# A change to a kernel

A Trainium2 kernel in raw Bass. Each change is traced through the code before it is run; then its result is given, and at the end why.

## The inputs

From the reference program:

~~~python
kernel_name = 'mk_sandwich_d1_jaxref_r8_afa092'
_drawn_inputs = setup_inputs
def setup_inputs(seed: int=0):
    np.random.seed(seed)
    _w = jnp.asarray
    def _L0_attn_setup():
        import jax, jax.numpy as jnp
        import numpy as np
        B, S, E, H = (4, 512, 128, 16)
        D = E // H
        def _phi(x):
            return jax.nn.elu(x) + 1.0
        key = jax.random.key(seed)
        k1, k2, k3 = jax.random.split(key, 3)
        x = jax.random.normal(k1, (B, S, E), dtype=jnp.float32)
        W_qkv = jax.random.normal(k2, (E, 3 * E), dtype=jnp.float32) * E ** (-0.5)
        b_qkv = jnp.zeros((3 * E,), dtype=jnp.float32)
        W_proj = jax.random.normal(k3, (E, E), dtype=jnp.float32) * E ** (-0.5)
        b_proj = jnp.zeros((E,), dtype=jnp.float32)
        return {'x': x, 'W_qkv': W_qkv, 'b_qkv': b_qkv, 'W_proj': W_proj, 'b_proj': b_proj}
    _L0_attn_in = _L0_attn_setup()
    def _L0_ffn_setup():
        import jax, jax.numpy as jnp
        import numpy as np
        EPS = 1e-05
        LN_EPS = 1e-05
        NUM_EXPERTS = 8
        TOP_K = 2
        HIDDEN = 128
        INTER = 256
        def _swiglu(x, wg, wu, wd):
            return jax.nn.silu(x @ wg) * (x @ wu) @ wd
        key = jax.random.key(seed)
        ks = jax.random.split(key, 10)
        B, S, H, I, E = (8, 512, HIDDEN, INTER, NUM_EXPERTS)
        std_h = 1.0 / np.sqrt(H)
        std_i = 1.0 / np.sqrt(I)
        return {'x': jax.random.normal(ks[0], (B, S, H), dtype=jnp.float32), 'ln_scale': jnp.ones((H,), dtype=jnp.float32), 'ln_bias': jnp.zeros((H,), dtype=jnp.float32), 'gate_w': jax.random.normal(ks[1], (E, H), dtype=jnp.float32) * 0.01, 'Wg': jax.random.normal(ks[2], (E, H, I), dtype=jnp.float32) * std_h, 'Wu': jax.random.normal(ks[3], (E, H, I), dtype=jnp.float32) * std_h, 'Wd': jax.random.normal(ks[4], (E, I, H), dtype=jnp.float32) * std_i, 'sWg': jax.random.normal(ks[5], (H, I), dtype=jnp.float32) * std_h, 'sWu': jax.random.normal(ks[6], (H, I), dtype=jnp.float32) * std_h, 'sWd': jax.random.normal(ks[7], (I, H), dtype=jnp.float32) * std_i}
    _L0_ffn_in = _L0_ffn_setup()
    _d = {'L0_attn_x': _L0_attn_in['x'], 'L0_attn_W_qkv': _L0_attn_in['W_qkv'], 'L0_attn_b_qkv': _L0_attn_in['b_qkv'], 'L0_attn_W_proj': _L0_attn_in['W_proj'], 'L0_attn_b_proj': _L0_attn_in['b_proj'], 'L0_ffn_ln_scale': _L0_ffn_in['ln_scale'], 'L0_ffn_ln_bias': _L0_ffn_in['ln_bias'], 'L0_ffn_gate_w': _L0_ffn_in['gate_w'], 'L0_ffn_Wg': _L0_ffn_in['Wg'], 'L0_ffn_Wu': _L0_ffn_in['Wu'], 'L0_ffn_Wd': _L0_ffn_in['Wd'], 'L0_ffn_sWg': _L0_ffn_in['sWg'], 'L0_ffn_sWu': _L0_ffn_in['sWu'], 'L0_ffn_sWd': _L0_ffn_in['sWd']}
    _x0 = _d['L0_attn_x']
    _d['L0_attn_x'] = jax.random.normal(jax.random.fold_in(jax.random.key(seed), 1), (8, 1024, 128), dtype=_x0.dtype)
    del _x0
    return _d
def setup_inputs(seed=0):
    import zlib
    import numpy as np
    out = dict(_drawn_inputs(seed))
    spreads = {'L0_attn_b_qkv': (0.0, 0.1),
     'L0_attn_b_proj': (0.0, 0.1),
     'L0_ffn_ln_scale': (1.0, 0.2),
     'L0_ffn_ln_bias': (0.0, 0.1)}
    factors = {}
    for name, (base, spread) in spreads.items():
        noise = np.random.default_rng([zlib.crc32(name.encode()), seed]).standard_normal(out[name].shape)
        drawn = base * np.exp(spread * noise) if base else spread * noise
        out[name] = jnp.asarray(drawn.astype(out[name].dtype))
    for name, factor in factors.items():
        out[name] = (out[name] * factor).astype(out[name].dtype)
    return out
~~~

## The kernel

This version passes the check below. Parts that the changes do not touch are left out, as marked.

~~~python
import concourse.bass as bass
from concourse import mybir
from contextlib import ExitStack
P = 128
E = 128
B, S = 8, 1024
NT = S // P
HEADS, D = 16, 8
INTER = 256
IC = INTER // P
NE = 8
TOK = B * S
W = 2 * P
CAP = TOK + W
ROW = E + 16
UNITS = 2 * TOK // W + NE
SLOTS = NE * CAP + NE * W
# ... lines 18 to 29 stand in the diff
LN_EPS = 1e-5
EPS = 1e-5
SHIFT = 17
X_STATS_AT = (16, 18, 19, 21, 22, 24, 25, 27)
# ... lines 34 to 51 left out
KEEP = 2 * NT * E + NT
def program(nc, x, w_qkv, b_qkv, w_proj, b_proj, ln_scale, ln_bias, gate_w, wg, wu, wd, swg, swu, swd, out):
    f32, f32r, bf16, i32 = mybir.dt.float32, mybir.dt.float32r, mybir.dt.bfloat16, mybir.dt.int32
    ALU, ACT, AX = mybir.AluOpType, mybir.ActivationFunctionType, mybir.AxisListType
    ds = bass.ds
    x_v = x.rearrange("b (p t) f -> b p (t f)", t=NT)
    out_v = out.rearrange("b (p t) f -> b p (t f)", t=NT)
    wgu_dram = nc.dram_tensor("wgu_dram", (NE, P, 2, 2 * INTER), f32, kind="Internal").ap()
    slots_dram = nc.dram_tensor("slots_dram", (SLOTS, ROW), f32, kind="Internal").ap()
# ... lines 61 to 63 left out
    with ctx:
        def sb(name, shape, dt=f32):
            return ctx.enter_context(nc.sbuf_tensor(name, shape, dt))
        def pb(name):
            return ctx.enter_context(nc.psum_tensor(name, [P, 512], f32))
        def sem(name):
            return ctx.enter_context(nc.semaphore(name))
# ... lines 71 to 99 left out
        keep = sb("keep", [P, B, KEEP])
# ... lines 101 to 106 left out
        q_e = sb("q_e", [P, 2, 512])
# ... lines 108 to 120 left out
        sum_r, gap_r, mean_r, var_r = (sb(f"{i}_r", [P, 2 * NT]) for i in ("sum", "gap", "mean", "var"))
        ve_a, nt_a, r_a = (sb(f"{i}_a", [P, NT]) for i in ("ve", "nt", "r"))
# ... lines 123 to 125 left out
        ve = sb("ve", [P, 2 * NT])
# ... lines 127 to 142 left out
        esum = sb("esum", [P, NT])
        den = sb("den", [P, NT])
        wden = sb("wden", [P, NT])
        pos = sb("pos", [P, NT, NE])
        slot_f = sb("slot_f", [P, 2 * NT])
# ... lines 148 to 157 stand in the diff
        cnt = sb("cnt", [P, NE])
        tl_i = sb("tl_i", [P, NE], i32)
        tl_s = sb("tl_s", [P, NE], i32)
        tl = sb("tl", [P, NE])
# ... lines 162 to 164 left out
        past = sb("past", [P, UNITS, NE])
        pk_sum = sb("pk_sum", [P, UNITS])
        pk_i = sb("pk_i", [P, UNITS], i32)
        unit_row = sb("unit_row", [P, UNITS], i32)
        unit_e = sb("unit_e", [P, 2 + UNITS])
        unit_ei = sb("unit_ei", [P, UNITS], i32)
        own_terms = sb("own_terms", [P, GROUPS, QU])
        own_f = sb("own_f", [P, GROUPS])
        own_i = sb("own_i", [P, GROUPS], i32)
        before_i = sb("before_i", [P, GROUPS], i32)
        unit_pack = sb("unit_pack", [P, GROUPS], i32)
        unit_ef = sb("unit_ef", [P, UNITS])
        unit_w = sb("unit_w", [P, UNITS], i32)
        pad_f = sb("pad_f", [P, NE])
# ... lines 179 to 185 stand in the diff
        bank_g = [pb("bank_g0"), pb("bank_g1")]
        bank_h = [pb("bank_h0"), pb("bank_h1")]
        ring = [bank_g[0], bank_h[0], bank_g[1], bank_h[1]]
        w_loaded, sw_loaded, ew_loaded = sem("w_loaded"), sem("sw_loaded"), sem("ew_loaded")
# ... lines 190 to 199 left out
        gate_ps, up_ps, y_ps, xbT_ps = sem("gate_ps"), sem("up_ps"), sem("y_ps"), sem("xbT_ps")
        cnt_ps = sem("cnt_ps")
        sgate_ps, sup_ps, sy_ps = sem("sgate_ps"), sem("sup_ps"), sem("sy_ps")
        xnT_sb, q_exp, kv_exp, uT_sb, r_done = sem("xnT_sb"), sem("q_exp"), sem("kv_exp"), sem("uT_sb"), sem("r_done")
        xbT_hi = sem("xbT_hi")
# ... lines 205 to 211 stand in the diff
        dve = sem("dve")
        sp_passed = sem("sp_passed")
        dve_passed, pool_passed = sem("dve_passed"), sem("pool_passed")
        att_sb, pq_sb, pk_sb, kvm_sb = sem("att_sb"), sem("pq_sb"), sem("pk_sb"), sem("kvm_sb")
        x1_done = sem("x1_done")
        r_ready, oh_ready, slots_ready, rc_ready = sem("r_ready"), sem("oh_ready"), sem("slots_ready"), sem("rc_ready")
        hid_sb, xbT_lo, yi_sb = sem("hid_sb"), sem("xbT_lo"), sem("yi_sb")
        w_split = sem("w_split")
        shid_sb = sem("shid_sb")
        pads_ready, table_ready = sem("pads_ready"), sem("table_ready")
# ... lines 222 to 228 stand in the diff
        pair_sum, pair_read = sem("pair_sum"), sem("pair_read")
        def of(b, n, k=0):
            return b * n + k
        def is_int(b):
            return isinstance(b, int)
        def w_unit(i):
            return wgu[0][:, i % WSLOTS * 2:i % WSLOTS * 2 + 2, :]
        def pair(b):
            places = [wgu[1][:, i * NE // 2:(i + 1) * NE // 2, :].bitcast(f32).rearrange("p e n -> p (e n)") for i in range(2)]
            places += [hid_s[:, :, :, :].rearrange("p a c n -> p (a c n)"), pad_rows[:, :, :].rearrange("p e n -> p (e n)")[:, 0:2 * NT * E]]
            return places[b % SLOTS_C].rearrange("p (t c n) -> p t c n", c=2, n=E)
        def late(b):
            return is_int(b) and b >= B - LATE
        def uT_at(b):
            return xnT if is_int(b) and b == B - 1 else uT
        def kept(b, a, z):
            return keep[:, ds(b, 1), a:z].rearrange("p b n -> p (b n)")
        def schedule(step):
            for s in range(B + 2):
                step(s, s % 2)
        def has(b):
            return not is_int(b) or 0 <= b < B
        block = ctx.enter_context(nc.Block())
        @block.sync
        def _(sp):
            def load_x(b):
                if b >= 2:
                    sp.wait_ge(x_loaded[b % 2], 16 * (b // 2))
                sp.dma_start(kept(b, 0, NT * E), x_v[b, :, :]).then_inc(x_loaded[b % 2], 16)
# ... lines 258 to 265 left out
            sp.dma_start(swgu[:, 0:INTER], swg).then_inc(sw_loaded, 16)
            sp.dma_start(swgu[:, INTER:2 * INTER], swu).then_inc(sw_loaded, 16)
            sp.dma_start(swdn[:, :].rearrange("p (c n) -> p c n", c=IC), swd.rearrange("(c p) n -> p c n", p=P)).then_inc(sw_loaded, 16)
            for h in range(2):
                e = slice(h * NE // 2, (h + 1) * NE // 2)
                stage = gu_stage[:, h, :].rearrange("p (e n) -> p e n", e=NE // 2)
                sp.dma_start(stage[:, :, 0:INTER], wg[e, :, :].rearrange("e p n -> p e n")).then_inc(ew_loaded, 16)
                sp.dma_start(stage[:, :, INTER:2 * INTER], wu[e, :, :].rearrange("e p n -> p e n")).then_inc(ew_loaded, 16)
# ... lines 274 to 276 left out
            sp.dma_start(slots_dram[NE * CAP:SLOTS, :].rearrange("(p e) n -> p (e n)", p=P),
                         spare_rows.rearrange("p e n -> p (e n)")).then_inc(spare_in, 16)
            for b in range(2, B):
                if b == 4:
                    sp.wait_ge(spare_in, 16)
                if b == B - 2:
# ... lines 283 to 287 left out
            for e in range(NE):
                row = sp.value_load(pad_i[0:1, e:e + 1], min_val=0, max_val=NE * CAP - W)
                sp.dma_start(slots_dram[ds(row, W), :].rearrange("(p t) n -> p (t n)", t=TILES),
                             pad_rows[:, TILES * e:TILES * e + TILES, :].rearrange("p t n -> p (t n)")).then_inc(pads_in, 16)
            def load_weights(n, i):
                e = sp.value_load(unit_ei[0:1, ds(n, 1)], min_val=0, max_val=NE - 1)
                sp.dma_start(w_unit(i).bitcast(f32).rearrange("p a n -> p (a n)"),
                             wgu_dram[ds(e, 1), :, :, :].rearrange("e p a n -> p (e a n)")).then_inc(w_in[i % WSLOTS], 16)
# ... lines 296 to 302 stand in the diff
                load_weights(i, i)
            sp.wait_ge(pads_in, 16 * NE)
            for lane in lane_out:
                sp.wait_ge(lane, 16 * (2 * NT // LANES) * B)
            for i in range(QU):
                load_unit(i, i)
            with sp.Fori(0, GROUPS - 1) as j:
                for i in range(QU):
                    sp.wait_ge(up_ps, of(j, QU, i + 1))
                    sp.sem_inc(sp_passed, 1)
                    load_weights(j * QU + i + WSLOTS, i)
                    if i % HALF == 0:
                        sp.wait_ge(yi_sb, of(j, 2, i // HALF + 1))
                        sp.sem_inc(sp_passed, 1)
                    load_unit(j * QU + i + QU, i)
            for i in range(QU - WSLOTS):
                sp.wait_ge(up_ps, UNITS - QU + i + 1)
                load_weights(UNITS - QU + i + WSLOTS, i)
            def load_pair(b):
                if b >= SLOTS_C:
# ... lines 323 to 332 stand in the diff
            for b in range(SLOTS_C + 2):
                load_pair(b)
            for b in range(B):
                store(b)
                if b + SLOTS_C + 2 < B:
                    load_pair(b + SLOTS_C + 2)
            sp.wait_ge(stored, 16 * B)
        @block.gpsimd
        def _(pool):
# ... lines 342 to 360 left out
            for i in range(QU):
# ... lines 362 to 378 left out
            pool.sem_inc(spares, 1)
# ... lines 380 to 384 left out
            for stage, (hi, lo) in halves:
                g.tensor_tensor(lo, stage, hi.bitcast(f32), ALU.subtract).then_inc(w_split, 1)
            def scatter(k, par):
                pool.wait_ge(slots_ready, k + 1)
                for i in range(2 * NT):
                    t, c = divmod(i, 2)
                    if i % LANES == 0:
                        if k < B - 1 and (k or i):
                            for lane in lane_out:
                                pool.wait_ge(lane, 16 * (k * (2 * NT // LANES) + i // LANES))
                        pool.sem_inc(pool_passed, 1)
                    g.indirect_dma_start(slots_dram, bass.IndirectOffsetOnAxis(ap=slot_i[par][:, c * NT + t:c * NT + t + 1], axis=0),
                                         u_row[par][:, t, :], None).then_inc(lane_out[i % LANES], 16)
            for k in range(B):
                scatter(k, k % 2)
            def scatter_y(n_, i, half):
                h, k = i // HALF, i % HALF
                if k == 0:
                    pool.wait_ge(yi_sb, half)
                for t in range(TILES):
                    pool.wait_ge(y_sb, TILES * n_ + t + 1)
                    pool.sem_inc(pool_passed, 1)
                    at = TILES * k + t
                    g.indirect_dma_start(routed_dram, bass.IndirectOffsetOnAxis(ap=yi[:, h, at:at + 1], axis=0), yb[h][:, at, :], None).then_inc(y_out[h], 16)
# ... lines 409 to 427 stand in the diff
            pe.wait_ge(consts, 1)
            pe.wait_ge(setup_ps, 1)
            mm(bank_h[0][:, 0:NE], ones[:, :], gate_s[:, :], start=True, stop=True)
            mm(bank_h[0][:, NE:2 * NE], ln_bi_w[:, :], gate_t[:, :], start=True, stop=True).then_inc(setup_ps, 1)
            def attn(k, uses):
                pe.wait_ge(kvm_sb, of(k, 1, 1))
                pe.wait_ge(pq_sb, of(k, 2, 2))
                for i in uses:
# ... lines 436 to 439 left out
                    for h in range(2):
                        t = 2 * i + h
                        last = mm(bank_p[i % 2][:, 256 * h:256 * h + E + HEADS], pqT[:, t * P:(t + 1) * P], kvm[:, :], start=True, stop=True)
                    last.then_inc(attn_ps, 1)
            def transpose_xn(f):
                pe.wait_ge(xn_act, of(f, 1, 1))
                for i in range(2):
# ... lines 447 to 456 left out
                    for t in range(4 * i, 4 * i + 4):
                        last = nc.tensor.transpose(bank_t[i][:, (t % 4) * P:(t % 4 + 1) * P], xn[:, t, :], ident[:, :])
                    last.then_inc(xnT_ps, 1)
            def queries(f):
                for i in range(2):
# ... lines 462 to 465 left out
                    mm(bank_p[i][:, :], wqkv[:, 0:E], xnT[:, i * 512:(i + 1) * 512], start=False, stop=True).then_inc(q_ps, 1)
            def keys_values(f):
                for i in range(4):
# ... lines 469 to 472 left out
                    for h in range(2):
# ... lines 474 to 476 left out
                        last = mm(o, xnT[:, t * P:(t + 1) * P], wqkv[:, E:3 * E], start=False, stop=True)
                    last.then_inc(kv_ps, 1)
                for t in range(NT):
                    if t % 2 == 0:
                        pe.wait_ge(pk_sb, of(f, 4, t // 2 + 1))
                    last = mm(bank_t[0][:, 0:E + 1], pk[:, t, :], v1[:, t, :], start=t == 0, stop=t == NT - 1)
                last.then_inc(sum_ps, 1)
            def shared(m, par, stage):
# ... lines 485 to 487 left out
                first = is_int(m) and m == 0 and half == 0
                def gate_up(c, which):
                    bank = ring[(k + 2 * c + which) % 4]
                    last = mm(bank[:, :], swgu[:, which * INTER + c * P:which * INTER + (c + 1) * P], uT_at(m)[:, half * 512:(half + 1) * 512], start=True, stop=True)
                    last.then_inc(sup_ps if which else sgate_ps, 1)
# ... lines 493 to 506 left out
                if stage in (4, 6):
                    pe.wait_ge(shid_sb, of(m, 4, 2 * half + 2))
                    for t in range(4):
                        for c in range(IC):
                            last = mm(ring[k % 4][:, t * P:(t + 1) * P], hid_s[:, half, c, t * P:(t + 1) * P], swdn[:, c * E:(c + 1) * E], start=c == 0, stop=c == IC - 1)
                    last.then_inc(sy_ps, 1)
            def transpose_u(k, par, uses):
                for i in uses:
# ... lines 515 to 517 left out
                    for t in range(4 * i, 4 * i + 4):
                        last = nc.tensor.transpose(bank_t[1 - i][:, (t % 4) * P:(t % 4 + 1) * P], u_row[par][:, t, 0:E], ident[:, :])
                    last.then_inc(uT_ps, 1)
            def logits(k):
                for t in range(NT):
                    if t % 4 == 0:
                        pe.wait_ge(uT_sb, of(k, 2, t // 4 + 1))
                    last = mm(bank_t[1][:, t * NE:(t + 1) * NE], uT_at(k)[:, t * P:(t + 1) * P], gate_c[:, :], start=True, stop=True)
                last.then_inc(logit_ps, 1)
            def ranks(m):
# ... lines 528 to 533 left out
                mm(o[:, 64:128], ones_bf[:, 0:P], total_bf[:, :].unsqueeze(1).to_broadcast([P, NT, NE]), start=False, stop=True).then_inc(rank_ps, 1)
# ... lines 535 to 559 left out
            def late_stages(a, z):
                for i in range(a, z):
                    shared(B - LATE + i // STAGES, (B - LATE + i // STAGES) % 2, i % STAGES)
                    if i == COUNT_AT:
                        pe.wait_ge(oh_ready, B + 1)
                        mm(bank_t[0][:, 0:NE], ones_bf[:, 0:P], total_bf[:, :], start=True, stop=True).then_inc(cnt_ps, 1)
# ... lines 566 to 572 left out
            pe.wait_ge(sy_sb, 2 * B)
# ... lines 574 to 576 left out
            def load_pack(j):
                pe.reg_load(pack_reg, unit_pack[0:1, ds(j, 1)])
            def group_experts():
                at = {i: 3 * (i if i >= 0 else QU + 2 + i) for i in range(-2, QU)}
                number = pe.snap(pack_reg, min_val=0, max_val=(1 << 3 * (QU + 2)) - 1)
# ... lines 582 to 599 stand in the diff
                pe.wait_ge(hid_sb, n_ + 1)
                if not first:
# ... lines 602 to 628 stand in the diff
            A = nc.scalar.activation
            def xnT_of(f):
                for i in range(2):
                    act.wait_ge(xnT_ps, of(f, 2, i + 1))
                    A(xnT[:, i * 512:(i + 1) * 512], bank_t[i][:, :], ACT.Copy).then_inc(xnT_sb, 1)
            def exps(f):
                for i in range(2):
                    act.wait_ge(q_ps, of(f, 2, i + 1))
                    A(q_e[:, i, :], bank_p[i][:, :], ACT.Exp, bias=minus1[:, 0:1]).then_inc(q_exp, 1)
                for i in range(4):
                    act.wait_ge(kv_ps, of(f, 4, i + 1))
                    o = bank_p[i % 2][:, :].rearrange("p (h n) -> p h n", h=2)
                    A(v1[:, 2 * i:2 * i + 2, 0:E], o[:, :, E:2 * E], ACT.Copy)
                    A(k_e[:, i % 2, :, :], o[:, :, 0:E], ACT.Exp, bias=minus1[:, 0:1]).then_inc(kv_exp, 1)
            def silu_of(n_, i):
                act.wait_ge(gate_ps, n_ + 1)
                A(act_g[:, i, :], bank_g[i][:, :], ACT.Silu).then_inc(silu, 1)
            def u_of(k, par):
                act.wait_ge(norm_done, of(k, 1, 3))
                for t in range(NT // 2, NT):
                    ins = A(u_row[par][:, t, 0:E], kept(k, t * E, (t + 1) * E), ACT.Identity, bias=nb_r[par][:, t:t + 1], scale=r_r[par][:, NT + t:NT + t + 1])
                ins.then_inc(u_act, 1)
            def xn_of(f, par):
                act.wait_ge(norm_done, of(f, 1, 1))
                for t in range(NT):
                    ins = A(xn[:, t, :], kept(f, t * E, (t + 1) * E), ACT.Identity, bias=nb_r[par][:, NT + t:NT + t + 1], scale=r_r[par][:, 2 * NT + t:2 * NT + t + 1])
                ins.then_inc(xn_act, 1)
            def router_exp(m):
                act.wait_ge(r_ready, of(m, 1, 1))
                A(r_exp[:, :, :], r_in[:, :, :], ACT.Exp).then_inc(r_done, 1)
            def uT_of(k, i):
                act.wait_ge(uT_ps, of(k, 2, i + 1))
                A(uT_at(k)[:, i * 512:(i + 1) * 512], bank_t[1 - i][:, :], ACT.Copy).then_inc(uT_sb, 1)
            def step(s, par):
# ... lines 663 to 667 left out
                if is_int(s) and s == B:
# ... lines 669 to 672 left out
                if is_int(k) and k == B - 1:
# ... lines 674 to 689 left out
            def shared(m, par, stage):
                half = 1 if stage in (3, 5, 6) else 0
                k = par * 2 + half
                if stage in (0, 2, 3, 5):
                    c = 1 if stage in (2, 5) else 0
                    act.wait_ge(sgate_ps, of(m, 4, 2 * half + c + 1))
                    if not (is_int(m) and m == 0 and half == 0):
                        act.wait_ge(shid_sb, of(m, 4, 2 * half + c - 1))
                    A(act_s[:, c, :], ring[(k + 2 * c) % 4][:, :], ACT.Silu).then_inc(ssilu, 1)
                if stage in (4, 6):
                    act.wait_ge(sy_ps, of(m, 2, half + 1))
                    A(kept(m, (NT + 4 * half) * E, (NT + 4 * half + 4) * E), ring[k % 4][:, :], ACT.Copy).then_inc(sy_sb, 1)
            def late_stages(a, z):
                for i in range(a, z):
                    shared(B - LATE + i // STAGES, (B - LATE + i // STAGES) % 2, i % STAGES)
            act.wait_ge(setup_ps, 3)
            xn_of(0, 0)
            xnT_of(0)
# ... lines 708 to 714 stand in the diff
                if not first and k == 0:
                    act.wait_ge(y_out[h], j * 16 * NT)
                for t in range(TILES):
                    at = TILES * k + t
# ... lines 719 to 740 stand in the diff
                    for t in range(act_tiles):
                        y = kept(first + h, (NT + t) * E, (NT + t + 1) * E)
                        at = slice(h * NT + t, h * NT + t + 1)
                        ins = A(y, y, ACT.Identity, bias=shift[:, g % 2, at], scale=r_c[:, g % 2, at])
                    ins.then_inc(y_normed, 1)
        @block.vector
        def _(dv):
            v = nc.vector
            base, n = [0], [0]
            def inc(ins):
                n[0] += 1
                ins.then_inc(dve, 1)
                return n[0]
            def wait(k=None):
                dv.wait_ge(dve, base[0] + (n[0] if k is None else k))
# ... lines 756 to 758 left out
            def rsqrt(dst, var, t):
                k = inc(v.tensor_scalar(dst.bitcast(i32), var.bitcast(i32), -0.5, float(0x5f3759df), ALU.mult, ALU.add))
                yield
                for _ in range(3):
                    wait(k)
                    k = inc(v.tensor_tensor(t, dst, dst, ALU.mult))
                    yield
                    wait(k)
                    k = inc(v.scalar_tensor_tensor(out=t, in0=t, scalar=-0.5, in1=var, op0=ALU.mult, op1=ALU.mult))
                    yield
                    wait(k)
# ... lines 770 to 788 stand in the diff
                    if t < NT - 1:
                        yield
                return k
            def moments(st, mean2, sums, gap, var, eps, k):
                wait(k)
                inc(v.scalar_tensor_tensor(out=sums, in0=st[:, :, 2], scalar=eps, in1=st[:, :, 5], op0=ALU.add, op1=ALU.add))
                k = inc(v.tensor_tensor(gap, st[:, :, 1], st[:, :, 4], ALU.subtract))
                yield
                inc(v.tensor_tensor(mean2, st[:, :, 1], st[:, :, 4], ALU.add))
                wait(k)
                k = inc(v.scalar_tensor_tensor(out=gap, in0=gap, scalar=0.25, in1=gap, op0=ALU.mult, op1=ALU.mult))
                yield
                wait(k)
                k = inc(v.scalar_tensor_tensor(out=var, in0=sums, scalar=1.0 / E, in1=gap, op0=ALU.mult, op1=ALU.add))
                yield
                wait(k)
# ... lines 805 to 808 left out
            def weights_setup():
                dv.wait_ge(consts, 1)
                dv.wait_ge(w_loaded, 16 * 7)
                inc(v.tensor_scalar(gate_s[:, :], gate_t[:, :], ln_sc[:, 0:1], None, ALU.mult))
                v.tensor_scalar(ln_bi_w[:, :], ones[:, :], ln_bi[:, 0:1], None, ALU.mult).then_inc(setup_ps, 1)
                c = inc(v.tensor_scalar(bias3[0:3, 0:2 * E], bias3[0:3, 0:2 * E], 1.0, None, ALU.add))
                yield
                for i in range(3):
# ... lines 817 to 820 left out
                    c = inc(v.scalar_tensor_tensor(out=bias_acc[0:3, :], in0=bias_part[0:3, :], scalar=ident[0:3, i:i + 1], in1=bias_acc[0:3, :], op0=ALU.mult, op1=ALU.add))
                    yield
                    if i < 2:
                        c = inc(v.tensor_tensor(bias3[0:3, :], bias3[0:3, :], bias_part[0:3, :], ALU.subtract))
# ... lines 825 to 828 left out
                v.tensor_copy(gate_b[:, :], bank_h[0][:, NE:2 * NE])
                v.scalar_tensor_tensor(out=gate_c[:, :], in0=bank_h[0][:, 0:NE], scalar=-1.0 / E, in1=gate_s[:, :], op0=ALU.mult, op1=ALU.add).then_inc(setup_ps, 1)
                yield
            def phi(f):
                for i in range(2):
                    dv.wait_ge(q_exp, of(f, 2, i + 1))
                    v.scalar_tensor_tensor(out=pqT[:, i * 512:(i + 1) * 512], in0=q_e[:, i, :], scalar=1.0, in1=bank_p[i][:, :],
                                           op0=ALU.min, op1=ALU.max).then_inc(pq_sb, 1)
                    yield
                for i in range(4):
                    dv.wait_ge(kv_exp, of(f, 4, i + 1))
                    v.scalar_tensor_tensor(out=pk[:, 2 * i:2 * i + 2, :], in0=k_e[:, i % 2, :, :], scalar=1.0,
                                           in1=bank_p[i % 2][:, :].rearrange("p (h n) -> p h n", h=2)[:, :, 0:E],
# ... lines 842 to 844 left out
                v.tensor_tensor(kvm[:, 0:E].rearrange("p (h m) -> p h m", m=D), bank_t[0][:, 0:E].rearrange("p (h m) -> p h m", m=D),
                                head_mask[:, :].unsqueeze(2).to_broadcast([P, HEADS, D]), ALU.mult)
                v.tensor_scalar(kvm[:, E:E + HEADS], head_mask[:, :], bank_t[0][:, E:E + 1], None, ALU.mult).then_inc(kvm_sb, 1)
                yield
# ... lines 849 to 855 stand in the diff
                        count = of(m, 4, 2 * half + c + 1)
                        dv.wait_ge(ssilu, count)
                        dv.wait_ge(sup_ps, count)
                        if not (is_int(m) and m == 0):
                            dv.wait_ge(sy_ps, of(m, 2, half - 1))
                        v.tensor_tensor(hid_s[:, half, c, :], act_s[:, c, :], ring[(par * 2 + half + 2 * c + 1) % 4][:, :], ALU.mult).then_inc(shid_sb, 1)
                        yield
            def attention(f):
                for i in range(4):
                    dv.wait_ge(attn_ps, of(f, 4, i + 1))
                    a = bank_p[i % 2][:, :].rearrange("p (h n) -> p h n", h=2)
# ... lines 867 to 872 left out
                    for h in range(2):
                        last = v.tensor_tensor(att[:, 2 * i + h, :].rearrange("p (h m) -> p h m", m=D), a[:, h, 0:E].rearrange("p (h m) -> p h m", m=D),
                                               zr[:, i % 2, h, :].unsqueeze(2).to_broadcast([P, HEADS, D]), ALU.mult)
                    last.then_inc(att_sb, 1)
                    yield
                dv.wait_ge(att_sb, of(f, 4, 4))
            def residual(k, par):
                x1 = kept(k, 0, NT * E).rearrange("p (t n) -> p t n", n=E)
                for t in range(NT):
                    last = v.scalar_tensor_tensor(out=x1[:, t, :], in0=att[:, t, :], scalar=r_a[:, t:t + 1], in1=kept(k, t * E, (t + 1) * E), op0=ALU.mult, op1=ALU.add)
                    if t < NT - 1:
                        yield
                last.then_inc(x1_done, 1)
# ... lines 886 to 888 left out
                dv.sem_inc(dve_passed, 1)
                yield from tile_stats(lambda t: x1[:, t, :], lambda t: st_r[par][:, t, :])
            def x_stats(g, par):
                dv.wait_ge(x_loaded[par], (g - par) * 8 + 16)
                dv.sem_inc(dve_passed, 1)
                yield from tile_stats(lambda t: kept(g, t * E, (t + 1) * E), lambda t: st_r[par][:, NT + t, :])
                yield
            def norms(k, g, par):
# ... lines 897 to 908 left out
                if k is not None and (not is_int(k) or k >= 2):
                    for lane in lane_out:
                        dv.wait_ge(lane, 16 * (2 * NT // LANES) * (k - 1))
                    dv.sem_inc(dve_passed, 1)
                v.scalar_tensor_tensor(out=nb_r[par][:, a:z], in0=mean_r[:, a:z], scalar=-0.5, in1=r_r[par][:, NT + a:NT + z], op0=ALU.mult, op1=ALU.mult).then_inc(norm_done, 1)
                yield
            def u_rows(k, par):
# ... lines 916 to 920 left out
                dv.sem_inc(dve_passed, 1)
                for t in range(NT // 2):
                    last = v.tensor_scalar(u_row[par][:, t, 0:E], kept(k, t * E, (t + 1) * E), r_r[par][:, NT + t:NT + t + 1], nb_r[par][:, t:t + 1], ALU.mult, ALU.add)
                    if t < NT // 2 - 1:
                        yield
                last.then_inc(u_dve, 1)
# ... lines 927 to 936 left out
            def router(m, par):
# ... lines 938 to 966 left out
                v.tensor_tensor(r_in[:, :, NE], m2[:, :], m1[:, :], ALU.subtract).then_inc(r_ready, 1)
# ... lines 968 to 988 left out
            def weights(m, par):
# ... lines 990 to 1004 left out
                v.scalar_tensor_tensor(out=u_row[par][:, :, E + 3], in0=r_exp[:, :, NE], scalar=-1.0, in1=wden[:, :], op0=ALU.add, op1=ALU.mult).then_inc(slots_ready, 1)
                yield
            def slots(m, par):
                dv.wait_ge(rank_ps, of(m, 1, 1))
                wait(total_at[0])
                v.tensor_tensor(pos[:, :, :], bank_t[1][:, 64:128].rearrange("p (t e) -> p t e", e=NE), per_e(region[:, :]), ALU.add).then_inc(rank_read, 1)
# ... lines 1011 to 1098 left out
            def final_step(m, par):
# ... lines 1100 to 1111 left out
                dv.wait_ge(slots_ready, B)
# ... lines 1113 to 1120 left out
            def step(s, par):
                if is_int(s) and s == B:
                    final_step(s - 1, 1 - par)
                    return
                side = [(phi(s) if has(s) else nothing(), PHI_AT),
                        (x_first(1, 1) if is_int(s) and s == 0 else x_stats(s + 2, par) if has(s + 2) else nothing(), X_STATS_AT),
# ... lines 1127 to 1130 left out
                if is_int(s) and s == 0:
# ... lines 1132 to 1145 left out
                if i in SETUP_AT:
                    next(setup_strand, None)
            for _ in setup_strand:
                pass
# ... lines 1150 to 1159 stand in the diff
                c = inc(v.tensor_tensor(other[:, h, :].rearrange("p (u t) -> p u t", t=TILES), x_[:, :, E + 1].rearrange("p (u t) -> p u t", t=TILES), own, ALU.not_equal))
                yield
                wait(c)
                c = inc(v.tensor_tensor(yw[:, h, :], other[:, h, :], x_[:, :, E + 3], ALU.mult))
                yield
                wait(c)
                inc(v.tensor_tensor(yi[:, h, :], other[:, h, :], x_[:, :, E], ALU.add))
                c = inc(v.tensor_tensor(yw[:, h, :], yw[:, h, :], x_[:, :, E + 2], ALU.add))
                yield
                wait(c)
                dv.sem_inc(yi_sb, 1)
                yield
            def units(j, first, final):
                for i in range(QU):
# ... lines 1174 to 1186 stand in the diff
                base[0], n[0] = (j - 1) * (2 * 4) + start, 0
                units(j, False, False)
                assert n[0] == 2 * 4
            base[0], n[0] = start + (GROUPS - 2) * 2 * 4, 0
            units(GROUPS - 1, False, True)
# ... lines 1192 to 1213 stand in the diff
                dv.wait_ge(rc_ready, g + 1)
                for h in range(batches):
                    for t in range(act_tiles, NT):
                        y = kept(first + h, (NT + t) * E, (NT + t + 1) * E)
                        at = slice(h * NT + t, h * NT + t + 1)
                        inc(v.tensor_scalar(y, y, r_c[:, g % 2, at], shift[:, g % 2, at], ALU.mult, ALU.add))
            def c_add(g, k):
                first, batches, _ = C_GROUPS[g]
                for b in range(first, first + batches):
                    wait(k)
                    dv.wait_ge(y_normed, b + 1)
                    v.tensor_tensor(kept(b, 0, NT * E), kept(b, 0, NT * E), kept(b, NT * E, 2 * NT * E), ALU.add).then_inc(res_ready, 1)
                    yield
            normed = None
            for g in range(len(C_GROUPS)):
                for _ in c_stats(g):
# ... lines 1230 to 1236 stand in the diff
                for _ in add:
                    pass
                c_norm(g)
                normed = n[0]
            for _ in c_add(len(C_GROUPS) - 1, normed):
# ... lines 1242 to 1244 left out
def kernel(**inputs):
    import numpy as _np
    import concourse.bacc as _bacc
    from concourse import mybir as _mybir
    from concourse.bass_utils import run_bass_kernel_spmd as _run
# ... lines 1250 to 1255 left out
    args.append(nc.dram_tensor("out_dram", (B, S, E), _mybir.dt.float32, kind="ExternalOutput").ap())
# ... lines 1257 to 1259 left out
~~~

## The check

Each version is built for the chip and then run in the instruction-level simulator with its race detector on. The run must end, and the outputs must be finite and agree with the reference within bounds. A version can fail by a data race, a semaphore race, a deadlock, NaN or inf, wrong values, a read of memory that it has not written, or a refusal by the build. The simulator fills memory that was never written with NaN and refuses most reads of bytes that still belong to an earlier tile.

## Change 1, to the kernel above

~~~diff
--- before.py
+++ after.py
@@ -18,12 +18,11 @@
 PADS = 2 * (NE * W + NE * W)
 TILES = 2
 WSLOTS = 4
+XDEEP = 4
 SLOTS_C = 4
 LANES = 4
-PAIRS_FIRST = 4
-C_ADD_AT = (11, 12)
-POOL_ADDS = 6
-C_GROUPS = ((0, 2, 8), (2, 2, 8), (4, 2, 8), (6, 1, 5), (7, 1, 5))
+C_ADD_AT = (2, 5)
+C_GROUPS = ((0, 1, 8), (1, 2, 8), (3, 2, 8), (5, 2, 8), (7, 1, 4))
 QU = 8
 GROUPS = UNITS // QU
 HALF = QU // 2
@@ -148,10 +147,10 @@
         act_s = sb("act_s", [P, 2, 512])
         hid_s = sb("hid_s", [P, 2, 2, 512])
         act_g = act_s
-        hid = hid_s[:, 0, :, :]
+        hid = hid_s[:, :, :, :].rearrange("p a c n -> p (a c) n")
         xb = u_row
         yb = [att, pk]
-        xbT = [sb("xbT_hi", [P, 2, W], f32r), sb("xbT_lo", [P, 2, W], f32r)]
+        xbT = [sb("xbT_hi", [P, XDEEP, W], f32r), sb("xbT_lo", [P, XDEEP, W], f32r)]
         yi = sb("yi", [P, 2, NT], i32)
         other = sb("other", [P, 2, NT])
         yw = sb("yw", [P, 2, NT])
@@ -179,7 +178,6 @@
         pad_i = sb("pad_i", [P, NE], i32)
         shift = sb("shift", [P, 2, 2 * NT])
         st_c = sb("st_c", [P, 2 * NT, 6])
-        mv_c = sb("mv_c", [P, 2 * NT, 2])
         r_c = sb("r_c", [P, 2, 2 * NT])
         bank_t = [pb("bank_t0"), pb("bank_t1")]
         bank_p = [pb("bank_p0"), pb("bank_p1")]
@@ -205,7 +203,6 @@
         ssilu, sy_sb = sem("ssilu"), sem("sy_sb")
         silu, y_sb = sem("silu"), sem("y_sb")
         y_normed = sem("y_normed")
-        pool_added = sem("pool_added")
         norm_done = sem("norm_done")
         u_dve, u_act, xn_act = sem("u_dve"), sem("u_act"), sem("xn_act")
         logit_read, rank_read = sem("logit_read"), sem("rank_read")
@@ -222,7 +219,7 @@
         res_ready = sem("res_ready")
         lane_out = [sem("lane_out0"), sem("lane_out1"), sem("lane_out2"), sem("lane_out3")]
         pads_in = sem("pads_in")
-        xb_in = [sem("xb_in0"), sem("xb_in1")]
+        xb_in = [sem(f"xb_in{i}") for i in range(QU)]
         y_out = [sem("y_out0"), sem("y_out1")]
         stored = sem("stored")
         pair_in = [sem(f"pair_in{i}") for i in range(SLOTS_C)]
@@ -296,7 +293,7 @@
             def load_unit(n, i):
                 row = sp.value_load(unit_row[0:1, ds(n, 1)], min_val=0, max_val=SLOTS - W)
                 sp.dma_start(xb[i // HALF][:, TILES * (i % HALF):TILES * (i % HALF) + TILES, :],
-                             slots_dram[ds(row, W), :].rearrange("(p t) n -> p t n", t=TILES)).then_inc(xb_in[i // HALF], 16)
+                             slots_dram[ds(row, W), :].rearrange("(p t) n -> p t n", t=TILES)).then_inc(xb_in[i], 16)
             sp.wait_ge(table_ready, 1)
             sp.wait_ge(w_out, 32)
             for i in range(WSLOTS):
@@ -323,10 +320,7 @@
                     sp.wait_ge(pair_read, b - SLOTS_C + 1)
                 sp.dma_start(pair(b).rearrange("p t c n -> p (t c n)"), routed_v[b, :, :]).then_inc(pair_in[b % SLOTS_C], 16)
             def store(b):
-                if b < POOL_ADDS:
-                    sp.wait_ge(pool_added, b + 1)
-                else:
-                    sp.wait_ge(res_ready, b - POOL_ADDS + 1)
+                sp.wait_ge(res_ready, b + 1)
                 sp.dma_start(out_v[b, :, :], kept(b, 0, NT * E)).then_inc(stored, 16)
             for i in range(2):
                 sp.wait_ge(y_out[i], 16 * NT * GROUPS)
@@ -409,19 +403,6 @@
             with pool.Fori(0, GROUPS) as j:
                 for i in range(QU):
                     scatter_y(j * QU + i, i, j * 2 + (i // HALF + 1))
-            def add_pair(b):
-                pool.wait_ge(pair_in[b % SLOTS_C], 16 * (b // SLOTS_C + 1))
-                pool.sem_inc(pool_passed, 1)
-                g.tensor_tensor(pair(b)[:, :, 0, :], pair(b)[:, :, 0, :], pair(b)[:, :, 1, :], ALU.add).then_inc(pair_sum, 1)
-            def add_x1(b):
-                pool.wait_ge(y_normed, b + 1)
-                g.tensor_tensor(kept(b, 0, NT * E), kept(b, 0, NT * E), kept(b, NT * E, 2 * NT * E), ALU.add).then_inc(pool_added, 1)
-            for b in range(PAIRS_FIRST):
-                add_pair(b)
-            for b in range(POOL_ADDS):
-                if b + PAIRS_FIRST < B:
-                    add_pair(b + PAIRS_FIRST)
-                add_x1(b)
         @block.tensor
         def _(pe):
             mm = nc.tensor.matmul
@@ -582,18 +563,16 @@
                 return {i: ((number >> at[i]) & (NE - 1)).with_bounds(min_val=0, max_val=NE - 1) for i in at}
             def transpose_x(j, i):
                 k = i % QU
-                if k % HALF == 0:
-                    pe.wait_ge(xb_in[k // HALF], (j + i // QU) * 16 * HALF + 16 * HALF)
+                pe.wait_ge(xb_in[k], (j + i // QU) * 16 + 16)
                 for t in range(TILES):
                     last = nc.tensor.transpose(bank_t[i % 2][:, t * P:(t + 1) * P], xb[k // HALF][:, TILES * (k % HALF) + t, 0:E], ident[:, :])
                 last.then_inc(xbT_ps, 1)
             def gate_up(j, n_, i):
                 pe.wait_ge(w_in[i % WSLOTS], j * (16 * QU // WSLOTS) + 16 * (i // WSLOTS) + 16)
-                pe.wait_ge(xbT_lo, n_ + 1)
                 for bank, which, done in ((bank_g, 0, gate_ps), (bank_p, 1, up_ps)):
                     for c in range(IC):
                         for a, x_ in ((0, 0), (0, 1), (1, 0)):
-                            last = mm(bank[i % 2][:, c * W:(c + 1) * W], w_unit(i)[:, a, which * INTER + c * P:which * INTER + (c + 1) * P], xbT[x_][:, i % 2, :],
+                            last = mm(bank[i % 2][:, c * W:(c + 1) * W], w_unit(i)[:, a, which * INTER + c * P:which * INTER + (c + 1) * P], xbT[x_][:, i % XDEEP, :],
                                       start=a + x_ == 0, stop=a == 1)
                     last.then_inc(done, 1)
             def down(n_, i, e, first):
@@ -602,27 +581,30 @@
                     pe.wait_ge(y_sb, TILES * n_ - TILES)
                 for t in range(TILES):
                     for c in range(IC):
-                        last = mm(bank_h[i % 2][:, t * E:(t + 1) * E], hid[:, i % 2, c * W + t * P:c * W + (t + 1) * P],
+                        last = mm(bank_h[i % 2][:, t * E:(t + 1) * E], hid[:, i % XDEEP, c * W + t * P:c * W + (t + 1) * P],
                                   wdn[:, ds(e, 1), c * E:(c + 1) * E].rearrange("p e n -> p (e n)"), start=c == 0, stop=c == IC - 1)
                 last.then_inc(y_ps, 1)
             def group(j, first, final):
                 e = group_experts()
                 for i in range(QU):
                     n_ = j * QU + i
-                    if not (final and i == QU - 1):
-                        transpose_x(j, i + 1)
+                    pe.wait_ge(xbT_lo, n_ + 1)
+                    if not (final and i >= QU - 2):
+                        transpose_x(j, i + 2)
                     gate_up(j, n_, i)
                     if i == PACK_AT and not final:
                         load_pack(j + 1)
-                    if not first or i >= 1:
-                        down(n_ - 1, (i - 1) % QU, e[i - 1], first and i < 3)
+                    if not first or i >= 2:
+                        down(n_ - 2, (i - 2) % QU, e[i - 2], first and i < 4)
                 return e
             load_pack(0)
             transpose_x(0, 0)
+            transpose_x(0, 1)
             group(0, True, False)
             with pe.Fori(1, GROUPS - 1) as j:
                 group(j, False, False)
             e = group(GROUPS - 1, False, True)
+            down(UNITS - 2, QU - 2, e[QU - 2], False)
             down(UNITS - 1, QU - 1, e[QU - 1], False)
         @block.scalar
         def _(act):
@@ -708,7 +690,7 @@
             schedule(step)
             def x_hi(n_, i):
                 act.wait_ge(xbT_ps, n_ + 1)
-                A(xbT[0][:, i, :], bank_t[i][:, 0:W], ACT.Copy).then_inc(xbT_hi, 1)
+                A(xbT[0][:, i % XDEEP, :], bank_t[i % 2][:, 0:W], ACT.Copy).then_inc(xbT_hi, 1)
             def y_of(n_, i, j, first):
                 h, k = i // HALF, i % HALF
                 act.wait_ge(y_ps, n_ + 1)
@@ -719,22 +701,26 @@
                     A(yb[h][:, at, :], bank_h[i % 2][:, t * E:(t + 1) * E], ACT.Copy, scale=yw[:, h, at:at + 1]).then_inc(y_sb, 1)
             def unit(j, i, first, final):
                 n_ = j * QU + i
-                if not final:
-                    x_hi(n_ + 1, (i + 1) % 2)
+                if not (final and i >= QU - 2):
+                    x_hi(n_ + 2, i + 2)
                 silu_of(n_, i % 2)
-                if i:
-                    y_of(n_ - 1, i - 1, j, first)
+                if i >= 2:
+                    y_of(n_ - 2, i - 2, j, first)
                 elif not first:
-                    y_of(n_ - 1, QU - 1, j - 1, False)
+                    y_of(n_ - 2, QU - 2 + i, j - 1, is_int(j) and j == 1)
             x_hi(0, 0)
+            x_hi(1, 1)
             for i in range(QU):
                 unit(0, i, True, False)
-            with act.Fori(1, GROUPS - 1) as j:
+            for i in range(QU):
+                unit(1, i, False, False)
+            with act.Fori(2, GROUPS - 1) as j:
                 for i in range(QU):
                     unit(j, i, False, False)
             for i in range(QU):
-                unit(GROUPS - 1, i, False, i == QU - 1)
-            y_of(UNITS - 1, QU - 1, GROUPS - 1, False)
+                unit(GROUPS - 1, i, False, True)
+            for i in range(QU - 2, QU):
+                y_of(UNITS - QU + i, i, GROUPS - 1, False)
             for g, (first, batches, act_tiles) in enumerate(C_GROUPS):
                 act.wait_ge(rc_ready, g + 1)
                 for h in range(batches):
@@ -770,19 +756,6 @@
                     k = inc(v.scalar_tensor_tensor(out=dst, in0=t, scalar=1.5, in1=dst, op0=ALU.add, op1=ALU.mult))
                     yield
                 wait(k)
-            def stats(src, st, mv, ve, tiles=NT):
-                for t in range(tiles):
-                    k = inc(v.bn_stats(st[:, t, :], src(t)))
-                    yield
-                wait(k)
-                dv.sem_inc(dve_passed, 1)
-                for t in range(tiles):
-                    k = inc(v.bn_aggr(mv[:, t, :], st[:, t, :]))
-                    yield
-                wait(k)
-                k = inc(v.tensor_scalar(ve, mv[:, 0:tiles, 1], LN_EPS, None, ALU.add))
-                yield
-                wait(k)
             def tile_stats(src, st):
                 for t in range(NT):
                     k = inc(v.bn_stats(st(t), src(t)))
@@ -849,7 +822,7 @@
             def hidden(n_, i):
                 dv.wait_ge(silu, n_ + 1)
                 dv.wait_ge(up_ps, n_ + 1)
-                v.tensor_tensor(hid[:, i, :], act_g[:, i, :], bank_p[i][:, :], ALU.mult).then_inc(hid_sb, 1)
+                v.tensor_tensor(hid[:, i % XDEEP, :], act_g[:, i % 2, :], bank_p[i % 2][:, :], ALU.mult).then_inc(hid_sb, 1)
             def products(m, par):
                 for half in range(2):
                     for c in range(2):
@@ -1150,10 +1123,11 @@
             schedule(step)
             def x_lo(n_, i):
                 dv.wait_ge(xbT_hi, n_ + 1)
-                v.tensor_tensor(xbT[1][:, i, :], bank_t[i][:, 0:W], xbT[0][:, i, :].bitcast(f32), ALU.subtract).then_inc(xbT_lo, 1)
+                v.tensor_tensor(xbT[1][:, i % XDEEP, :], bank_t[i % 2][:, 0:W], xbT[0][:, i % XDEEP, :].bitcast(f32), ALU.subtract).then_inc(xbT_lo, 1)
             def tails(j, h, first):
                 x_ = xb[h]
-                dv.wait_ge(xb_in[h], j * 16 * HALF + 16 * HALF)
+                for k in range(h * HALF, (h + 1) * HALF):
+                    dv.wait_ge(xb_in[k], j * 16 + 16)
                 if not first:
                     dv.wait_ge(y_out[h], j * 16 * NT)
                 own = unit_ef[:, ds(j * QU + h * HALF, HALF)].unsqueeze(2).to_broadcast([P, HALF, TILES])
@@ -1174,13 +1148,13 @@
                     n_ = j * QU + i
                     t = tails(j, i // HALF, first) if i % HALF == 0 else iter(())
                     next(t, None)
-                    if not (final and i == QU - 1):
-                        x_lo(n_ + 1, (i + 1) % 2)
+                    if not (final and i >= QU - 2):
+                        x_lo(n_ + 2, i + 2)
                     for _ in t:
                         pass
-                    hidden(n_, i % 2)
-            dv.wait_ge(xb_in[0], 16 * HALF)
+                    hidden(n_, i)
             x_lo(0, 0)
+            x_lo(1, 1)
             units(0, True, False)
             start = base[0] + n[0]
             with dv.Fori(1, GROUPS - 1) as j:
@@ -1192,22 +1166,28 @@
             def c_stats(g):
                 first, batches, _ = C_GROUPS[g]
                 for b in range(first, first + batches):
+                    dv.wait_ge(pair_in[b % SLOTS_C], 16 * (b // SLOTS_C + 1))
+                    v.tensor_tensor(pair(b)[:, :, 0, :], pair(b)[:, :, 0, :], pair(b)[:, :, 1, :], ALU.add).then_inc(pair_sum, 1)
                     dv.wait_ge(pair_sum, b + 1)
                     shared = kept(b, NT * E, 2 * NT * E).rearrange("p (t n) -> p t n", n=E)
                     v.tensor_tensor(shared, shared, pair(b)[:, :, 0, :], ALU.add).then_inc(pair_read, 1)
                 dv.wait_ge(pair_read, first + batches)
                 dv.sem_inc(dve_passed, 1)
-                yield from stats(lambda t: kept(first + t // NT, (NT + t % NT) * E, (NT + t % NT + 1) * E), st_c, mv_c, ve[:, 0:batches * NT], batches * NT)
+                n_t = batches * NT
+                for t in range(n_t):
+                    c = inc(v.bn_stats(st_c[:, t, :], kept(first + t // NT, (NT + t % NT) * E, (NT + t % NT + 1) * E)))
+                    yield
+                yield from moments(st_c[:, 0:n_t, :], mean_r[:, 0:n_t], sum_r[:, 0:n_t], gap_r[:, 0:n_t], ve[:, 0:n_t], E * LN_EPS, c)
             def c_scale(g):
                 first, batches, _ = C_GROUPS[g]
                 n_t = batches * NT
                 r, z = r_c[:, g % 2, 0:n_t], shift[:, g % 2, 0:n_t]
                 yield from rsqrt(r, ve[:, 0:n_t], nt_[:, 0:n_t])
-                c = inc(v.tensor_tensor(z, mv_c[:, 0:n_t, 0], r, ALU.mult))
+                c = inc(v.scalar_tensor_tensor(out=z, in0=mean_r[:, 0:n_t], scalar=-0.5, in1=r, op0=ALU.mult, op1=ALU.mult))
                 yield
                 wait(c)
                 z = z.rearrange("p (b t) -> p b t", b=batches)
-                v.tensor_tensor(z, keep[:, first:first + batches, 2 * NT * E:KEEP], z, ALU.subtract).then_inc(rc_ready, 1)
+                v.tensor_tensor(z, keep[:, first:first + batches, 2 * NT * E:KEEP], z, ALU.add).then_inc(rc_ready, 1)
                 yield
             def c_norm(g):
                 first, batches, act_tiles = C_GROUPS[g]
@@ -1230,7 +1210,7 @@
                     pass
                 if g >= 2:
                     dv.wait_ge(y_normed, C_GROUPS[g - 1][0])
-                add = c_add(g - 1, normed) if g and C_GROUPS[g - 1][0] >= POOL_ADDS else iter(())
+                add = c_add(g - 1, normed) if g else iter(())
                 for i, _ in enumerate(c_scale(g)):
                     if i in C_ADD_AT:
                         next(add, None)
~~~

### Trace

1. Inventory, in the diff's order.
 - Constants: `XDEEP = 4` is added, `PAIRS_FIRST` and `POOL_ADDS` go, `C_ADD_AT` and `C_GROUPS` change.
 - Buffers: `hid` becomes four slots of `hid_s`; `xbT` becomes four slots deep; `mv_c` goes.
 - Semaphores: `pool_added` goes; `xb_in` becomes eight, one per unit.
 - SP: `load_unit` increments `xb_in[i]`; `store` always waits on `res_ready`.
 - Pool: `add_pair` and `add_x1` go.
 - PE: per-unit `xb_in` wait; the `xbT_lo` wait moves from `gate_up` to `group`; transposes run two ahead; `down` runs two behind.
 - ACT: `x_hi` two ahead, `y_of` two behind, group 1 peeled.
 - DVE: `stats` goes; `hidden` and `x_lo` are re-indexed; `x_lo` is two ahead; `tails` waits on four semaphores; pair sums move here; statistics come from `moments`.

2. Shapes and space. `hid_s` is [P,2,2,512], so `p (a c) n` gives four slots of 512 floats, and `hid[:, i % XDEEP, ...]` is in range. `xbT` grows by 2 × 2 × 256 × 4 = 4096 bytes per partition, and `mv_c` returns 128. The full total cannot be formed from the printed lines. `C_GROUPS` sums to 1+2+2+2+1 = 8 batches, at most 16 tiles, which fits `sum_r`, `gap_r`, `mean_r` and `st_c`.

3. Bank `bank_t[i % 2]`. At PE trip n the order is `pe.wait_ge(xbT_lo, n_ + 1)`, then the transpose of unit n+2 into `bank_t[n % 2]`. Its former readers are `x_hi(n)` and `x_lo(n)`. `x_lo(n)` waits `xbT_hi >= n+1`, so `xbT_lo >= n+1` covers both reads. For n=0, transpose(2) follows `x_lo(0)`; for n=1, transpose(3) follows `x_lo(1)`. This bank is ordered.

4. Slots of `xbT`. `x_hi(n+2)` writes slot (n+2)%4, last read by `gate_up(n-2)`. It waits for `xbT_ps >= n+3`, raised by a transpose issued at trip n after `gate_up(n-2)`. The Trainium skill's TensorE page says matmuls start and complete in program order, so that increment covers the old reads.

5. Banks `bank_g` and `bank_p`: what holds `gate_up(n)` back until unit n-2 has been read out of parity n%2? In the old `group`, trip n-1 ran `down(n_ - 1, ...)`, that is down of unit n-2, with `pe.wait_ge(hid_sb, n_ + 1)`, so `hid_sb >= n-1` was met before `gate_up(n)`. `hidden(n-2)` itself waits for `silu`, so both banks had been read.
 In the new `group`, trip n runs `gate_up(j, n_, i)` first and `down(n_ - 2, ...)` after it. Run by hand:
 - trip 0: wait `xbT_lo >= 1`, transpose(2), gate_up(0), no down.
 - trip 1: wait `xbT_lo >= 2`, transpose(3), gate_up(1), no down.
 - trip 2: wait `xbT_lo >= 3`, transpose(4), gate_up(2) into `bank_g[0]` and `bank_p[0]`, and only then down(0) with `hid_sb >= 1`.
 No `hid_sb` wait of the routed loop precedes gate_up(2).

6. Does `xbT_lo >= 3` imply `hidden(0)`? The DVE order is `x_lo(0)`, `x_lo(1)`, then in `units` at i=0: `next(t)`, `x_lo(2)`, the rest of `tails`, `hidden(0, 0)`. The third increment of `xbT_lo` comes from `x_lo(2)`, issued before `hidden(0)`. The rest of `tails` stands between them with several dependent operations. So the wait does not cover `hidden(0)`'s read of `bank_p[0]`.

7. Does it cover `silu_of(0)`? ACT runs `x_hi(0)`, `x_hi(1)`, then `unit(0, 0)`: `x_hi(2)` followed by `silu_of(0, 0)`. `x_lo(2)` needs only `xbT_hi >= 3`, met by `x_hi(2)`, before the Silu reads `bank_g[0]`. That read is not covered either.

8. Other waits before gate_up(2). `pe.wait_ge(xb_in[4], 16)` concerns a DMA issued in the SP prologue. `w_in[2] >= 16` is the prologue's `load_weights(2)`. Neither follows `silu` or `hid_sb`. `up_ps` is raised by PE itself. The hunks print `gate_up` and `group` whole, so no left-out line lies between these operations. The gap stays open.

9. A middle trip, group j, i=5, unit n. PE has done down(n-3) at the previous trip, so `hid_sb >= n-2`, meaning `hidden(n-3)` is done. `xbT_lo >= n+1` comes from `x_lo(n)`, issued at DVE trip n-2 before `hidden(n-2)`. Both fall one unit short of what parity n%2 needs. The last trip, n = UNITS-1, has the same form, with down(UNITS-3) after the gate matmuls.

10. `act_g` shows the same shortage. `silu_of(n)` overwrites `act_g[n % 2]`, read by `hidden(n-2)`. `y_of(n-3)` at the preceding ACT trip proves `hidden(n-3)`; `gate_ps >= n+1` proves that PE passed `xbT_lo >= n+1`, which does not cover `hidden(n-2)`. So the ACT write against the DVE read of unit n-2 is unordered in SBUF too.

11. Slots of `hid`. `hidden(n)` writes slot n%4, last read by down(n-4), issued at trip n-2. `up_ps >= n+1` is later on PE, so this is ordered. `down(n)` into `bank_h[n % 2]` waits `y_sb >= 2n-2`, which covers `y_of(n-2)`; units 0 and 1 skip it by `first and i < 4`.

12. Deadlock. `tails(j, 1)` at i=4 waits for `y_out[1]` of group j-1, whose last rows come from `y_of` at ACT trip (j,1), fed by down at PE trip (j,1) and `hid_sb` of the previous group. All precede DVE trip (j,4). Pack offsets for -2 and -1 are 24 and 27, within 30 bits; the packing lines are left out.

13. Tail phase. DVE increments `pair_sum` and then waits on it before using the pair. `moments` gives the mean doubled, so `scalar=-0.5` gives minus mean times r, matching the switch to `ALU.add`. `store(b)` waits `res_ready >= b+1`, and `c_add` now covers all eight batches in order.

14. Weighing. The indexing, the transposed inputs and the tail phase close. The fault is in steps 5 to 10: the `down` wait that protected reuse of the gate and up banks now stands behind the matmuls that reuse them. The missing ordering exists on every schedule from unit 2 on, even where timing would happen to keep the accesses apart. A collision or overwritten value would follow only from unlucky timing, so the race detector is expected to report first, on `bank_g[0]`, `bank_p[0]` or `act_g`.

Verdict before the run: it fails with a data race (chance of passing: 6 in 100).

### Result

The version failed with a data race.

~~~text
PsumBankConflict: PSUM bank conflict (core 0): PE WRITE(bank_g0) and the earlier Activation READ(bank_g0) both use PSUM bank 4, partitions 0-31, and nothing orders them: the earlier instruction is Activation instruction #268 and engine PE is only synchronized with Activation instructions through #267.
Prior Instruction I-4102 : ACT Activation wait:S[gate_ps]>=1 out=[dt.float32@act_s_set:[[1024, 128], [1, 512]]] in=[dt.float32@bank_g0_set:[[512, 128], [1, 512]], 0, 1, 0] func=ActivationFunctionType.Silu  update:S[silu]++1
Current Instruction I-2676 :  PE Matmult wait:S[w_in2]>=16 out=[dt.float32@bank_g0_set:[[512, 128], [1, 256]]] in=[dt.float32r@xbT_hi_set+512:[[1024, 128], [1, 256]], dt.float32r@wgu_hi_set+2048:[[4096, 128], [1, 128]]] start_tensor_calc=True stop_tensor_calc=False tile_size=(128, 128) tile_position=(0, 0) 
~~~

## Trying a fix

Step 5 found this. I-4102, waiting for `gate_ps` >= 1, is unit 0's Silu; I-2676, waiting for `w_in2` >= 16, is `gate_up(2)`. PE's knowledge ends at Activation #267; the Silu is #268. `hid_sb` >= n-1 before `gate_up(n)` also mends `bank_p` and `act_g`.

~~~diff
--- before.py
+++ after.py
@@ -592,4 +592,6 @@
                     if not (final and i >= QU - 2):
                         transpose_x(j, i + 2)
+                    if not first or i >= 2:
+                        pe.wait_ge(hid_sb, n_ - 1)
                     gate_up(j, n_, i)
                     if i == PACK_AT and not final:
~~~

`hid_sb` >= n-1 means `hidden(n-2)` has finished, and that follows the Silu of unit n-2. Both bank reads then precede `gate_up(n)`, and `gate_ps` carries the order on to the write of `act_g`. `hidden(n-2)` needs only matmuls already issued and rows of the preceding group, so no cycle appears. The remaining risk is a fault hidden behind this one, in the tail phase or in left-out lines such as the packing of experts. Chance of passing: 86 in 100.

The patched version passed the check.

The pass confirms that the added wait, with the tail phase and the space total, satisfies the check; the patched version was not run on a chip. It cures the fault and keeps the change. The gate matmuls lose overlap with `hidden(n-2)`. `bank_g` alone needs only a wait on `silu` before the gate matmuls, but then the up matmuls still need `hid_sb`, and with `act_g` two slots deep its reuse must still be ordered. The forecast's "needs only" is false: `tails` also waits for its own group's loads, `dv.wait_ge(xb_in[k], j * 16 + 16)`.

## Why change 1 failed

Before the change, `down(n_ - 1, ...)` ran one trip earlier, and its `pe.wait_ge(hid_sb, n_ + 1)` protected the banks that the next matmuls reuse.

The rule comes from the message ("nothing orders them") and from the Trainium skill's PSUM page: a TensorE write and a ScalarE read in one bank and quadrant at once raise `PSUM_COLLISION` and can return wrong data. The hardware does not arbitrate, so a chip would be harmed whenever the two meet, and also whenever the matmul overwrites the bank before the Silu has read it; this was not run on a chip.

The trace in hindsight. The trace's verdict was right. Steps 5 and 7 decided it, and the message names the pair that they predict, at unit 2. Step 12 left the packing lines open and step 2 the space total; the patched version, which leaves both as they were, passes and settles them for the simulator.

The further faults that the trace named, on `bank_p` and `act_g`, were not reported by the failing run. Steps 6, 9 and 10 hold against the code. In the patched version `hid_sb >= n_ - 1` stands before the up matmuls as well, and `gate_ps` carries the same order to `silu_of(n)`, so neither fault remains.

To carry over. When a software pipeline is deepened by moving a consumer stage one trip later, list the waits inside that stage and check which earlier-stage bank or buffer reuse they also protected, especially where the PSUM banks stay two deep.
